# A change to a kernel

A Trainium2 kernel in raw Bass. Each change is traced through the code before it is run; then its result is given, and at the end why.

## The inputs

From the reference program:

~~~python
kernel_name = 'mk_recurrent_d1_jaxref_r8_604d7a'
~~~

The reference program's inputs, by name, type and shape:

~~~text
L0_attn_x: float32 [4, 1024, 128]
L0_attn_ln1_w: float32 [6, 128]
L0_attn_ln1_b: float32 [6, 128]
L0_attn_wq: float32 [6, 128, 128]
L0_attn_wk: float32 [6, 128, 128]
L0_attn_wv: float32 [6, 128, 128]
L0_attn_wo: float32 [6, 128, 128]
L0_attn_bo: float32 [6, 128]
L0_attn_ln2_w: float32 [6, 128]
L0_attn_ln2_b: float32 [6, 128]
L0_attn_w1: float32 [6, 128, 512]
L0_attn_w2: float32 [6, 512, 128]
L0_ffn_router_w: float32 [8, 128]
L0_ffn_router_b: float32 [8]
L0_ffn_expert_w: float32 [8, 128, 128]
L0_ffn_expert_b: float32 [8, 128]
~~~

## The kernel

This version passes the check below. Parts that the changes do not touch are left out, as marked.

~~~python
from contextlib import ExitStack
import concourse.bass as bass
from concourse import mybir
ALU = mybir.AluOpType
ACT = mybir.ActivationFunctionType
AX_X = mybir.AxisListType.X
F32 = mybir.dt.float32
F32R = mybir.dt.float32r
I32 = mybir.dt.int32
U32 = mybir.dt.uint32
BF16 = mybir.dt.bfloat16
EPS = 1e-5
SLOPE = 0.01
def build_program(nc, x_in, ln_params, wq, wk, wv, wo, bo, w1, w2, router_wT, router_b, expert_wT, expert_b, out):
    NBATCH, T, D = x_in.shape
    L = wq.shape[0]
    FF = w1.shape[2]
    E = router_wT.shape[1]
    H = 8
    DH = D // H
    P = 128
    NT = T // P
    HALF = T // 2
# ... lines 24 to 26 left out
    with ExitStack() as ctx:
# ... lines 28 to 34 left out
        psM = ps("psM", [P, T])
# ... lines 36 to 39 left out
        X = sb("X", [P, NBATCH, T])
        gate = sb("gate", [P, NBATCH, T])
        wq_all = sb("wq_all", [P, L, D])
# ... lines 43 to 47 left out
        lnp = sb("lnp", [P, 4, L])
        bo_row = sb("bo_row", [1, L, D])
# ... lines 50 to 54 left out
        minus_half = sb("minus_half", [P, NT])
        rank = sb("rank", [P, E])
        NORMS = 2 + NBATCH
        st = sb("st", [P, NORMS, NT, 6])
        sdiff = sb("sdiff", [P, NORMS, NT])
        sdev = sb("sdev", [P, NORMS, NT])
        negmean = sb("negmean", [P, NORMS, NT])
        veps = sb("veps", [P, NORMS, NT])
        rstd = sb("rstd", [P, NORMS, NT])
        shift = sb("shift", [P, NORMS, NT])
# ... lines 65 to 68 left out
        xnT = sb("xnT", [P, T])
# ... lines 70 to 74 left out
        qmax = sb("qmax", [P, NT * H])
        qsum = sb("qsum", [P, NT * H])
        qrec = sb("qrec", [P, NT * H])
        qe = sb("qe", [P, T])
        qsm = sb("qsm", [P, T])
        qsmT = sb("qsmT", [P, T])
# ... lines 81 to 98 left out
        rwT = sb("rwT", [P, E])
# ... lines 100 to 120 left out
        count = sb("count", [P, E])
# ... lines 122 to 140 left out
        bvm = sb("bvm", [P, D])
        sorted_x = nc.dram_tensor("sorted_x", [SLOTS * P, D], F32).ap()
        sorted_y = nc.dram_tensor("sorted_y", [SLOTS * P, D], F32).ap()
        expert_rows = nc.dram_tensor("expert_rows", [E, P, 2 * D], F32).ap()
# ... lines 145 to 151 left out
        def sig(name):
            if name not in S:
                S[name] = sem(name)
            return S[name]
        def wait(eng, name, value):
            if isinstance(value, int) and value <= 0:
# ... lines 158 to 163 stand in the diff
            return max(0, min(n, ITEMS - 1) - 1)
        def xh1_parts(n):
            return 2 * min(n + 1, NBATCH) + 4 * max(0, n + 1 - NBATCH)
        def in_front(n):
            return n < 2
        def bank_pair(a):
            return a[:, :, :].rearrange("p a t -> p (a t)")
        def attention_bank(n):
            return bank_pair(psH) if in_front(n) else psT[:, :]
        def there(n):
            return 0 <= n < ITEMS
        def parts(n):
            return xn2_hi[:, n % 2, :], xn2_lo[:, n % 2, :]
        def tile(a, t):
            return a[:, t * P:(t + 1) * P]
        def by_head(a):
            return a.rearrange("p (g d) -> p g d", d=DH)
        def over_head(a):
            return a.unsqueeze(2).broadcast_to([P, NT * H, DH])
# ... lines 183 to 194 left out
        def _(sp):
# ... lines 196 to 272 left out
            sp.dma_start(expert_all[:, :, 0:D], expert_wT).then_inc(sig("expert_loaded"), 16)
# ... lines 274 to 304 left out
        def _(pe):
            def transposes(dst, src):
                for t in range(NT):
                    last = nc.tensor.transpose(tile(dst, t), tile(src, t), ident[:, :])
                return last
# ... lines 310 to 313 left out
            def first_items_by_feature(b):
# ... lines 315 to 321 stand in the diff
                pe.wait_ge(sig("x0_ready"), 2 * b + half + 1)
                if half == 0:
                    wait(pe, "lg_ready", b)
                else:
                    pe.wait_ge(sig("xn0T_ready"), 2 * b + 1)
                for t in range(4):
                    last = nc.tensor.transpose(tile(psY, t), xb(gate, b, (4 * half + t) * P, P), ident[:, :])
                last.then_inc(sig("t0_done"), 1)
            def logits(b):
                pe.wait_ge(sig("router_loaded"), 32)
                pe.wait_ge(sig("xn0T_ready"), 2 * b + 2)
                for t in range(NT):
                    last = nc.tensor.matmul(psY[:, t * E:(t + 1) * E], tile(expert_tokens(b), t), rwT[:, :],
                                            start=True, stop=True)
                last.then_inc(sig("logits_done"), 1)
# ... lines 337 to 345 left out
            def turn_rows(g):
                pe.wait_ge(sig("sorted_loaded"), 16 * (GROUP + 1) * (g + 1))
                pe.wait_ge(sig("mix_ready"), FIRST + g - 1)
                for k in range(GROUP):
                    last = nc.tensor.transpose(psS[:, k * P:(k + 1) * P], xs[:, k, :], ident[:, :])
                last.then_inc(sig("xs_turned"), 1)
            def apply_expert(g):
                pe.wait_ge(sig("xsT_ready"), g + 1)
                for k in range(GROUP):
                    last = nc.tensor.matmul(psS[:, k * P:(k + 1) * P], tile(xsT, k), wb[:, k, 0:D], start=True, stop=True)
                last.then_inc(sig("ys_done"), 1)
# ... lines 357 to 360 left out
            def value_bias(l):
                if l == 0:
                    pe.wait_ge(sig("param_loaded"), 16 * 2)
# ... lines 364 to 374 left out
            def hidden(n, *chunks):
                if not there(n):
                    return
                for i in chunks:
                    half, c = i // NC, i % NC
                    if n == 0 and i == 0:
                        pe.wait_ge(sig("xnT_ready"), NBATCH)
# ... lines 382 to 386 left out
                    wait(pe, "hid_ready", NF * n + i - 1)
# ... lines 388 to 391 left out
            def output(n, *chunks):
                if not there(n):
                    return
                for i in chunks:
# ... lines 396 to 399 left out
                    if c == 0:
                        wait(pe, "y_added", 2 * n + i // NC)
                    for t in range(4):
                        last = nc.tensor.matmul(tile(psY, t), tile(hid[:, c, :], t), w2_all[:, n // NBATCH, c, :],
                                                start=(c == 0 and t == 0), stop=(c == NC - 1), skip_group_check=True)
                    last.then_inc(sig("y_done"), 1)
            def keys(n):
                if there(n):
                    pe.wait_ge(sig("xnT_ready"), n + 1)
                    if n > 0 and in_front(n - 1):
                        pe.wait_ge(sig("expkT_ready"), n)
                    else:
                        wait(pe, "x1_added", n)
                    for h in (0, 1):
                        last = nc.tensor.matmul(psT[:, h * HALF:(h + 1) * HALF], wk_all[:, n // NBATCH, :],
                                                xnT[:, h * HALF:(h + 1) * HALF], start=True, stop=True)
                    last.then_inc(sig("k_done"), 1)
# ... lines 417 to 428 stand in the diff
                    pe.wait_ge(sig("expk_ready"), n + 1)
                    transposes(psT, expk).then_inc(sig("tk_done"), 1)
            def key_sums(n):
                if there(n):
                    pe.wait_ge(sig("expkT_ready"), n + 1)
                    wait(pe, "mix_ready", n)
# ... lines 435 to 438 left out
                    for t in range(NT):
                        last = nc.tensor.matmul(psS[:, 0:D], tile(xh1[:, n % 2, :], t), tile(expkT, t),
                                                start=(t == 0), stop=(t == NT - 1))
                    last.then_inc(sig("g_done"), 1)
            def context(n):
                if there(n):
                    pe.wait_ge(sig("gT_ready"), n + 1)
                    nc.tensor.matmul(psS[:, 0:D], wv_all[:, n // NBATCH, :], gT[:, :], start=True, stop=True) \
                        .then_inc(sig("ctx_done"), 1)
            def mixing(n):
                if there(n):
# ... lines 450 to 467 stand in the diff
                    last.then_inc(sig("attn_done"), 1)
# ... lines 469 to 479 stand in the diff
            first_items_by_feature(0)
# ... lines 481 to 490 left out
            keys(1)
# ... lines 492 to 498 stand in the diff
            attention(0)
# ... lines 500 to 502 left out
            key_sums(1)
# ... lines 504 to 510 stand in the diff
            value_bias(2)
# ... lines 512 to 521 left out
            hidden(0, 1)
# ... lines 523 to 529 stand in the diff
            ranks()
# ... lines 531 to 555 left out
            context(3)
# ... lines 557 to 563 stand in the diff
            attention(3)
# ... lines 565 to 588 left out
            output(2, 5)
# ... lines 590 to 596 stand in the diff
            value_bias(5)
# ... lines 598 to 607 left out
            output(3, 3)
# ... lines 609 to 615 stand in the diff
            attention(5)
# ... lines 617 to 630 left out
            context(6)
# ... lines 632 to 638 stand in the diff
            output(4, 4)
# ... lines 640 to 656 left out
            hidden(5, 5)
# ... lines 658 to 664 stand in the diff
            queries(8)
# ... lines 666 to 681 left out
# ... lines 682 to 688 stand in the diff
# ... lines 689 to 709 left out
# ... lines 710 to 716 stand in the diff
# ... lines 717 to 736 left out
# ... lines 737 to 743 stand in the diff
# ... lines 744 to 781 left out
        def _(act):
# ... lines 783 to 803 left out
            def norm1(n, part):
                if there(n):
# ... lines 806 to 812 left out
                    for t in (2 * part, 2 * part + 1):
# ... lines 814 to 817 left out
                        last = nc.scalar.activation(tile(xh1[:, n % 2, :], t), xb(src, n % NBATCH, t * P, P),
                                                    ACT.Identity, bias=to, scale=by)
                    last.then_inc(sig("xh1_ready"), 1)
            def norm2(n, part):
                if there(n):
# ... lines 823 to 826 left out
                    for t in (2 * part, 2 * part + 1):
                        last = nc.scalar.activation(tile(xh2, t), xb(X, n % NBATCH, t * P, P), ACT.Identity,
                                                    bias=shift[:, 1, t:t + 1], scale=rstd[:, 1, t:t + 1])
                    last.then_inc(sig("xh2_ready"), 1)
            def attention_input(n):
                if there(n):
                    wait(act, "k_done", n)
                    wait(act, "q_done", n)
                    if n < NBATCH:
                        act.wait_ge(sig("t1_done"), n + 1)
                        act.wait_ge(sig("param_loaded"), 16 * 2)
                        nc.scalar.activation(xnT[:, :], bank_pair(psH), ACT.Identity, bias=param(1, n),
                                             scale=param(0, n)).then_inc(sig("xnT_ready"), 1)
                    else:
                        act.wait_ge(sig("turned1_ready"), 16 * NQ * (turned_before1(n) + 1))
                        nc.scalar.activation(natural(xnT[:, :]), by_tile(turned1[:, :]), ACT.Identity,
                                             bias=param(1, n), scale=param(0, n)).then_inc(sig("xnT_ready"), 1)
            def hidden_input(n):
                if not there(n):
                    return
                wait(act, "xn2_lo_ready", 2 * n)
# ... lines 848 to 856 left out
                wait(act, "h_done", NF * (n - 1))
                nc.scalar.activation(parts(n)[0], xn2[:, :], ACT.Copy).then_inc(sig("xn2_hi_ready"), 1)
            def exp_keys(n):
                if there(n):
                    act.wait_ge(sig("negkmax_ready"), n + 1)
                    wait(act, "tk_done", n)
                    nc.scalar.activation(expk[:, :], psT[:, :], ACT.Exp, bias=negkmax[:, n % 2:n % 2 + 1],
                                         accum_out=ksum[:, n % 2:n % 2 + 1]).then_inc(sig("expk_ready"), 1)
            def keys_by_token(n):
                if there(n):
                    act.wait_ge(sig("tk_done"), n + 1)
                    wait(act, "g_done", n)
                    nc.scalar.activation(expkT[:, :], psT[:, :], ACT.Copy).then_inc(sig("expkT_ready"), 1)
            def exp_queries(n):
# ... lines 871 to 884 stand in the diff
            act.dma_start(rb_bc[:, :], router_b.rearrange("(a e) -> a e", a=1).broadcast_to([P, E])) \
                .then_inc(sig("router_loaded"), 16)
# ... lines 887 to 893 left out
# ... lines 894 to 900 stand in the diff
# ... lines 901 to 906 left out
# ... lines 907 to 913 stand in the diff
# ... lines 914 to 922 left out
# ... lines 923 to 929 stand in the diff
# ... lines 930 to 949 left out
# ... lines 950 to 956 stand in the diff
# ... lines 957 to 973 left out
# ... lines 974 to 980 stand in the diff
# ... lines 981 to 992 left out
# ... lines 993 to 999 stand in the diff
# ... lines 1000 to 1017 left out
# ... lines 1018 to 1024 stand in the diff
# ... lines 1025 to 1036 left out
            keys_by_token(7)
# ... lines 1038 to 1044 stand in the diff
            exp_keys(8)
# ... lines 1046 to 1057 left out
            norm1(9, 2)
# ... lines 1059 to 1065 stand in the diff
                hidden_input(s - 3)
# ... lines 1067 to 1085 left out
                norm1(s, 2)
# ... lines 1087 to 1093 stand in the diff
            slope(20, 7)
# ... lines 1095 to 1108 left out
            keys_by_token(23)
# ... lines 1110 to 1116 stand in the diff
            slope(22, 1)
# ... lines 1118 to 1137 left out
        def _(dve):
            def tile_statistics(norm, name, src, tiles=range(NT)):
                for t in tiles:
                    last = nc.vector.bn_stats(st[:, norm, t, :], src(t))
                last.then_inc(sig(name + "_st"), 1)
            def token_statistics(norm, name, st_count, count):
                dve.wait_ge(sig(name + "_st"), st_count)
                nc.vector.tensor_tensor(negmean[:, norm, :], st[:, norm, :, 1], st[:, norm, :, 4], ALU.add)
                nc.vector.tensor_tensor(sdiff[:, norm, :], st[:, norm, :, 1], st[:, norm, :, 4], ALU.subtract)
                nc.vector.tensor_tensor(sdev[:, norm, :], st[:, norm, :, 2], st[:, norm, :, 5], ALU.add) \
                    .then_inc(sig(name + "_sum"), 1)
                dve.wait_ge(sig(name + "_sum"), count)
                nc.vector.tensor_tensor(sdiff[:, norm, :], sdiff[:, norm, :], sdiff[:, norm, :], ALU.mult)
                nc.vector.tensor_scalar(negmean[:, norm, :], negmean[:, norm, :], -0.5, None, ALU.mult)
                nc.vector.tensor_scalar(sdev[:, norm, :], sdev[:, norm, :], 1.0 / D, EPS, ALU.mult, ALU.add) \
                    .then_inc(sig(name + "_sq"), 1)
                dve.wait_ge(sig(name + "_sq"), count)
                nc.vector.scalar_tensor_tensor(veps[:, norm, :], sdiff[:, norm, :], 0.25, sdev[:, norm, :],
                                               ALU.mult, ALU.add).then_inc(sig(name + "_var"), 1)
            def input_statistics(b):
# ... lines 1158 to 1162 left out
                for t in range(NT):
                    last = nc.vector.bn_stats(st[:, k, t, :], xb(xraw, b, t * P, P))
# ... lines 1165 to 1181 left out
            def first_norm1_half(b):
                dve.wait_ge(sig("both_shift_ready"), b + 1)
                wait(dve, "g_done", b - 1)
                for t in range(NT // 2, NT):
                    last = nc.vector.tensor_scalar(tile(xh1[:, b % 2, :], t), xb(xraw, b, t * P, P),
# ... lines 1187 to 1189 left out
            def last_norm2_half():
# ... lines 1191 to 1193 left out
                for t in range(NT // 2, NT):
                    last = nc.vector.tensor_scalar(tile(xh2, t), xb(X, n % NBATCH, t * P, P), rstd[:, 1, t:t + 1],
# ... lines 1196 to 1304 left out
                tile_statistics(0, "ln1", lambda t: xb(X, batch, t * P, P), range(4 * half, 4 * half + 4))
# ... lines 1306 to 1319 left out
            def gated(b):
                dve.wait_ge(sig("gate_ready"), b + 1)
                dve.wait_ge(sig("y_added"), 2 * (4 * L - NBATCH + b) + 2)
                nc.vector.tensor_tensor(gate[:, b, :], gate[:, b, :], X[:, b, :], ALU.mult).then_inc(sig("gated"), 1)
            def gate_last():
# ... lines 1325 to 1328 left out
                nc.vector.tensor_tensor(X[:, b, :], gate[:, b, :], X[:, b, :], ALU.mult).then_inc(sig("gated"), 1)
            def last_output(half):
# ... lines 1331 to 1338 left out
                nc.vector.tensor_tensor(xraw[:, b, cols], xraw[:, b, cols], gate[:, b, cols], ALU.add) \
                    .then_inc(sig("last_out_ready"), 1)
            def leaky(n, *chunks):
                if there(n):
                    for i in chunks:
                        dve.wait_ge(sig("hsl_ready"), NF * n + i + 1)
                        wait(dve, "y_done", NF * n + i - 3)
                        nc.vector.tensor_tensor(hid[:, i % NC, :], psH[:, i % 2, :], hsl[:, i % 2, :], ALU.max) \
                            .then_inc(sig("hid_ready"), 1)
            def add_attention(n):
                if there(n):
                    dve.wait_ge(sig("attn_done"), n + 1)
# ... lines 1351 to 1353 left out
                    nc.vector.tensor_tensor(X[:, n % NBATCH, :], before[:, n % NBATCH, :], attention_bank(n), ALU.add) \
                        .then_inc(sig("x1_added"), 1)
# ... lines 1356 to 1373 stand in the diff
                    dve.wait_ge(sig("xh1_ready"), xh1_parts(n))
                    wait(dve, "through1_ready", 16 * k)
                    if k == 0:
                        dve.wait_ge(sig("rows_zeroed"), 16 * (SLOTS // NT))
                    nc.vector.transpose(blocks1[:, :], by_block(xh1[:, n % 2, :])).then_inc(sig("blocks1_ready"), 1)
            def blocks_of_norm2(n):
                if there(n) and 0 < n < ITEMS - 1:
                    k = turned_before2(n)
                    dve.wait_ge(sig("xh2_ready"), 4 * (n + 1))
                    wait(dve, "through2_ready", 16 * k)
# ... lines 1384 to 1386 left out
            def key_maxima(n):
                if there(n):
# ... lines 1389 to 1403 stand in the diff
                    nc.vector.tensor_reduce(qsum[:, :], by_head(qe[:, :]), AX_X, ALU.add) \
# ... lines 1405 to 1411 left out
            def scale_key_sums(n):
                if there(n):
                    dve.wait_ge(sig("g_done"), n + 1)
                    nc.vector.tensor_scalar(gT[:, :], psS[:, 0:D], param(0, n), None, ALU.mult) \
# ... lines 1416 to 1423 left out
            def finish_mix(n):
                if there(n):
# ... lines 1426 to 1429 left out
                    wait(dve, "attn_done", n)
                    nc.vector.scalar_tensor_tensor(mix[:, :], psS[:, 0:D], krec[:, 0:1], bias[:, n // NBATCH, :],
                                                   ALU.mult, ALU.add).then_inc(sig("mix_ready"), 1)
# ... lines 1433 to 1435 left out
            def value_bias(l):
# ... lines 1437 to 1439 left out
                nc.vector.tensor_scalar(bvm[:, :], eighths[:, :], psS[:, 0:1], None, ALU.mult) \
                    .then_inc(sig("bv_ready"), 1)
            def output_bias(l):
                dve.wait_ge(sig("bias_done"), l + 1)
                nc.vector.tensor_copy(bias[:, l, :], psS[:, 0:D]).then_inc(sig("bias_ready"), 1)
# ... lines 1445 to 1452 left out
            first_norm1_half(1)
# ... lines 1454 to 1460 stand in the diff
            sum_reciprocals(0)
# ... lines 1462 to 1471 stand in the diff
            query_sums(1)
# ... lines 1473 to 1475 left out
            first_norm1_half(3)
# ... lines 1477 to 1484 stand in the diff
            output_bias(2)
# ... lines 1486 to 1494 left out
            blocks_of_norm2(1)
# ... lines 1496 to 1501 stand in the diff
            leaky(0, 4)
# ... lines 1503 to 1513 left out
            statistics1(4, 1)
# ... lines 1515 to 1521 stand in the diff
            scale_key_sums(3)
# ... lines 1523 to 1529 left out
            leaky(1, 6)
# ... lines 1531 to 1536 stand in the diff
            statistics2(3)
# ... lines 1538 to 1544 left out
            variances1(5)
# ... lines 1546 to 1552 stand in the diff
            query_sums(4)
# ... lines 1554 to 1563 left out
            finish_mix(4)
# ... lines 1565 to 1576 stand in the diff
            query_sums(5)
# ... lines 1578 to 1585 left out
            statistics1(7, 0)
# ... lines 1587 to 1596 stand in the diff
            blocks_of_norm2(5)
# ... lines 1598 to 1615 left out
            finish_mix(6)
# ... lines 1617 to 1628 stand in the diff
            sum_reciprocals(7)
# ... lines 1630 to 1634 left out
            finish_mix(7)
# ... lines 1636 to 1645 stand in the diff
            variances1(9)
# ... lines 1647 to 1658 left out
            def slot(s):
                add_y(s - 4, 0)
                statistics1(s, 0)
                if s % NBATCH == 3 and s < ITEMS:
# ... lines 1663 to 1668 stand in the diff
                statistics1(s, 1)
                if group_of(s) is not None:
                    expert_bias(group_of(s))
                leaky(s - 3, 0)
# ... lines 1673 to 1679 stand in the diff
                query_sums(s - 1)
# ... lines 1681 to 1688 left out
                slot(s)
# ... lines 1690 to 1695 stand in the diff
            add_y(20, 1)
# ... lines 1697 to 1703 stand in the diff
            query_sums(23)
# ... lines 1705 to 1710 left out
# ... lines 1711 to 1716 stand in the diff
# ... lines 1717 to 1741 left out
        def _(pool):
# ... lines 1743 to 1770 left out
            def half_negative():
# ... lines 1772 to 1779 stand in the diff
                nc.gpsimd.tensor_tensor(shift[:, norm, :], negmean[:, norm, :], rstd[:, norm, :], ALU.mult) \
                    .then_inc(sig(name + "_shift"), 1)
            def first_deviations(b):
# ... lines 1783 to 1785 left out
                nc.gpsimd.tensor_tensor(both_rstd[:, b, :], both_var[:, b, :], minus_half[:, :], ALU.pow) \
                    .then_inc(sig("both_rstd_ready"), 1)
                pool.wait_ge(sig("both_rstd_ready"), b + 1)
                nc.gpsimd.tensor_tensor(both_shift[:, b, :], negmean[:, 2 + b, :], both_rstd[:, b, :], ALU.mult) \
                    .then_inc(sig("both_shift_ready"), 1)
            def input_deviations(b):
                pool.wait_ge(sig("in_var"), b + 1)
                nc.gpsimd.tensor_tensor(rstd[:, 2 + b, :], veps[:, 2 + b, :], minus_half[:, :], ALU.pow) \
                    .then_inc(sig("in_rstd"), 1)
                pool.wait_ge(sig("in_rstd"), b + 1)
                nc.gpsimd.tensor_tensor(shift[:, 2 + b, :], negmean[:, 2 + b, :], rstd[:, 2 + b, :], ALU.mult) \
                    .then_inc(sig("in_shift"), 1)
            def normalise_input(b, half):
                pool.wait_ge(sig("in_shift"), b + 1)
                for t in range(half * NT // 2, (half + 1) * NT // 2):
                    last = nc.gpsimd.tensor_scalar(xb(gate, b, t * P, P), xb(xraw, b, t * P, P),
                                                   rstd[:, 2 + b, t:t + 1], shift[:, 2 + b, t:t + 1],
                                                   ALU.mult, ALU.add)
                last.then_inc(sig("x0_ready"), 1)
            def scatter(tiles):
                pool.wait_ge(sig("row_ready"), 1)
                pool.wait_ge(sig("x0_ready"), 2 * NBATCH)
                pool.wait_ge(sig("rows_zeroed"), 16 * (SLOTS // NT))
# ... lines 1809 to 1812 left out
            def gather(tiles):
                pool.wait_ge(sig("sorted_rows_out"), 16 * (NGROUP + 1))
                for u in tiles:
                    nc.gpsimd.indirect_dma_start(xb(gate, u // NT, (u % NT) * P, P), None, sorted_y,
                                                 bass.IndirectOffsetOnAxis(row_index[:, u:u + 1], 0)) \
                        .then_inc(sig(f"gathered_{u // NT}"), 16)
            def weigh(b):
                pool.wait_ge(sig(f"gathered_{b}"), 16 * NT)
                pool.wait_ge(sig("top_weight_ready"), 1)
                by_tile = gate[:, b, :].rearrange("p (t d) -> p t d", d=D)
                nc.gpsimd.tensor_tensor(by_tile, by_tile,
                                        top_weight[:, b * NT:(b + 1) * NT].unsqueeze(2).broadcast_to([P, NT, D]),
                                        ALU.mult).then_inc(sig("weighted"), 1)
            def split_w1(l):
                pool.wait_ge(sig("w1_hi_ready"), l + 1)
                nc.gpsimd.tensor_tensor(w1_lo[:, :, :], w1_all[:, l, :].rearrange("p (m c) -> p c m", c=NC),
                                        w1_hi[:, :, :].bitcast(F32), ALU.subtract).then_inc(sig("w1_staged"), 1)
            def low_part(n, half):
                if there(n):
                    pool.wait_ge(sig("xn2_hi_ready"), n + 1)
                    cols = slice(half * HALF, (half + 1) * HALF)
                    hi, lo = parts(n)
                    nc.gpsimd.tensor_tensor(lo[:, cols], xn2[:, cols], hi[:, cols].bitcast(F32), ALU.subtract) \
                        .then_inc(sig("xn2_lo_ready"), 1)
# ... lines 1837 to 1853 stand in the diff
# ... lines 1854 to 1857 left out
            def add_last_input():
                pool.wait_ge(sig("gated"), 3)
                nc.gpsimd.tensor_tensor(xraw[:, NBATCH - 1, :], xraw[:, NBATCH - 1, :], X[:, NBATCH - 1, :], ALU.add) \
                    .then_inc(sig("input_gated"), 1)
            def add_input(b, count):
                pool.wait_ge(sig("gated"), count)
                nc.gpsimd.tensor_tensor(xraw[:, b, :], xraw[:, b, :], gate[:, b, :], ALU.add) \
# ... lines 1865 to 1876 left out
# ... lines 1877 to 1882 stand in the diff
            normalise_input(2, 0)
# ... lines 1884 to 1889 stand in the diff
# ... lines 1890 to 1892 left out
# ... lines 1893 to 1903 stand in the diff
# ... lines 1904 to 1906 left out
# ... lines 1907 to 1912 stand in the diff
            deviations1(6)
            move_rows(7, 0)
# ... lines 1915 to 1920 stand in the diff
            deviations2(5)
            low_part(4, 0)
# ... lines 1923 to 1928 stand in the diff
            move_rows(8, 1)
            move_rows(8, 2)
# ... lines 1931 to 1936 stand in the diff
            low_part(6, 0)
# ... lines 1938 to 1943 stand in the diff
            def slot(s):
# ... lines 1945 to 1951 left out
# ... lines 1952 to 1957 stand in the diff
# ... lines 1958 to 1964 left out
# ... lines 1965 to 1970 stand in the diff
# ... lines 1971 to 2007 left out
~~~

## The check

Each version is built for the chip and then run in the instruction-level simulator with its race detector on. The run must end, and the outputs must be finite and agree with the reference within bounds. A version can fail by a data race, a semaphore race, a deadlock, NaN or inf, wrong values, a read of memory that it has not written, or a refusal by the build. The simulator fills memory that was never written with NaN and refuses most reads of bytes that still belong to an earlier tile. The race detector takes semaphore waits and drains, with what follows from them, as order. Queue order serves between TensorE's matmuls and transposes, except in the row-tile case below; on another engine it does not order a compute instruction's write after an earlier compute instruction's read, whatever the distance. It also counts as data races, when nothing orders them, two engines on one PSUM bank and 32-partition quadrant, reads included; two matmuls from different row tiles of one tiling mode into one bank and quadrant; and two Pool instructions in which different Q7 cores both read or both write the same 16 partitions, the cores being counted from each operand's start partition. A wait on an engine's compute instruction covers its earlier compute instructions. Most reads of SBUF or PSUM bytes last written under another tensor's name are refused, padding included.

## Change 1, to the kernel above

~~~diff
--- before.py
+++ after.py
@@ -158,6 +158,18 @@
                 return
             eng.wait_ge(sig(name), value)
         ITEMS = NBATCH * L
+        STATS_FIRST, STATS_END = 10, 19
+        DIFF_FIRST, DIFF_END = 4, 24
+        def pool_makes_statistics(n):
+            return STATS_FIRST <= n < STATS_END
+        def pool_subtracts_maxima(n):
+            return DIFF_FIRST <= n < DIFF_END
+        def by_pool(n):
+            return max(0, min(n, STATS_END) - STATS_FIRST)
+        def by_vector2(n):
+            return n - by_pool(n)
+        def by_vector1(n):
+            return turned_before1(n) - by_pool(n)
         def turned_before1(n):
             return max(0, min(n, ITEMS) - NBATCH)
         def turned_before2(n):
@@ -315,7 +327,6 @@
                 pe.wait_ge(sig("xh1_ready"), xh1_parts(b))
                 pe.wait_ge(sig("xh1_half_ready"), b + 1)
                 wait(pe, "xnT_ready", b)
-                wait(pe, "qsmT_ready", b - 1)
                 wait(pe, "x1_added", b - 1)
                 transposes(bank_pair(psH), xh1[:, b % 2, :]).then_inc(sig("t1_done"), 1)
             def normalised_tiles(b, half):
@@ -417,12 +428,12 @@
             def queries(n):
                 if there(n):
                     pe.wait_ge(sig("xnT_ready"), n + 1)
-                    wait(pe, "qe_ready", n)
+                    wait(pe, "q_turned", n)
                     if n == 3:
                         pe.wait_ge(sig("place_step"), 2)
-                    for t in range(NT):
-                        last = nc.tensor.matmul(tile(psM, t), tile(xnT, t), wq_all[:, n // NBATCH, :],
-                                                start=True, stop=True)
+                    for h in (0, 1):
+                        last = nc.tensor.matmul(psM[:, h * HALF:(h + 1) * HALF], wq_all[:, n // NBATCH, :],
+                                                xnT[:, h * HALF:(h + 1) * HALF], start=True, stop=True)
                     last.then_inc(sig("q_done"), 1)
             def keys_by_token(n):
                 if there(n):
@@ -450,18 +461,12 @@
                     pe.wait_ge(sig("ctx_ready"), n + 1)
                     nc.tensor.matmul(psS[:, 0:D], ctxT[:, :], wo_all[:, n // NBATCH, :], start=True, stop=True) \
                         .then_inc(sig("mix_done"), 1)
-            def queries_by_feature(n):
-                if there(n):
-                    pe.wait_ge(sig("qsm_ready"), n + 1)
-                    if in_front(n):
-                        pe.wait_ge(sig("xnT_ready"), n + 2)
-                    else:
-                        pe.wait_ge(sig("expkT_ready"), n + 1)
-                    transposes(attention_bank(n), qsm).then_inc(sig("tq_done"), 1)
             def attention(n):
                 if there(n):
                     pe.wait_ge(sig("mix_ready"), n + 1)
                     pe.wait_ge(sig("qsmT_ready"), n + 1)
+                    if not in_front(n):
+                        pe.wait_ge(sig("expkT_ready"), n + 1)
                     for t in range(NT):
                         last = nc.tensor.matmul(tile(attention_bank(n), t), tile(qsmT, t), mix[:, :],
                                                 start=True, stop=True)
@@ -469,11 +474,11 @@
             def norm2_by_feature(n):
                 if n == 0:
                     pe.wait_ge(sig("xh2_ready"), 4)
-                    pe.wait_ge(sig("qe_ready"), 3)
+                    pe.wait_ge(sig("q_turned"), 3)
                 else:
                     pe.wait_ge(sig("xh2_ready"), 4 * n + 2)
                     pe.wait_ge(sig("last_xh2_ready"), 1)
-                    pe.wait_ge(sig("qe_ready"), n + 1)
+                    pe.wait_ge(sig("q_turned"), n + 1)
                 transposes(psM, xh2).then_inc(sig("t2_done"), 1)
             warm_up()
             value_bias(0)
@@ -492,7 +497,6 @@
             context(0)
             queries(1)
             mixing(0)
-            queries_by_feature(0)
             normalised_tiles(1, 1)
             keys_by_token(1)
             value_bias(1)
@@ -504,7 +508,6 @@
             keys(2)
             context(1)
             queries(2)
-            queries_by_feature(1)
             mixing(1)
             normalised_tiles(2, 0)
             keys_by_token(2)
@@ -523,7 +526,6 @@
             context(2)
             logits(3)
             mixing(2)
-            queries_by_feature(2)
             hidden(0, 2)
             hidden(0, 3)
             attention(2)
@@ -557,7 +559,6 @@
             output(1, 2)
             hidden(1, 5)
             hidden(1, 6)
-            queries_by_feature(3)
             mixing(3)
             output(1, 3)
             value_bias(4)
@@ -590,7 +591,6 @@
             output(2, 6)
             output(2, 7)
             mixing(4)
-            queries_by_feature(4)
             hidden(3, 0)
             hidden(3, 1)
             attention(4)
@@ -609,7 +609,6 @@
             key_sums(5)
             hidden(3, 5)
             context(5)
-            queries_by_feature(5)
             mixing(5)
             hidden(3, 6)
             hidden(3, 7)
@@ -632,7 +631,6 @@
             hidden(4, 4)
             hidden(4, 5)
             output(4, 2)
-            queries_by_feature(6)
             output(4, 3)
             hidden(4, 6)
             hidden(4, 7)
@@ -658,7 +656,6 @@
             key_sums(7)
             hidden(5, 6)
             context(7)
-            queries_by_feature(7)
             mixing(7)
             hidden(5, 7)
             attention(7)
@@ -682,7 +679,6 @@
             mixing(8)
             hidden(6, 5)
             output(6, 3)
-            queries_by_feature(8)
             hidden(6, 6)
             hidden(6, 7)
             def slot(s):
@@ -710,7 +706,6 @@
                 context(s - 1)
                 hidden(s - 3, 5)
                 output(s - 3, 3)
-                queries_by_feature(s - 1)
                 mixing(s - 1)
                 hidden(s - 3, 6)
                 hidden(s - 3, 7)
@@ -737,7 +732,6 @@
             key_sums(23)
             hidden(21, 6)
             context(23)
-            queries_by_feature(23)
             mixing(23)
             hidden(21, 7)
             attention(23)
@@ -871,14 +865,6 @@
                 if there(n):
                     act.wait_ge(sig("qe_ready"), n + 1)
                     nc.scalar.activation(qe[:, :], qe[:, :], ACT.Exp).then_inc(sig("expq_ready"), 1)
-            def queries_by_feature(n):
-                if there(n):
-                    act.wait_ge(sig("tq_done"), n + 1)
-                    wait(act, "attn_done", n)
-                    nc.scalar.activation(qsmT[:, :], attention_bank(n), ACT.Copy).then_inc(sig("qsmT_ready"), 1)
-            act.dma_start(rwT[:, :], router_wT).then_inc(sig("router_loaded"), 16)
-            act.dma_start(lnp[:, :, :], ln_params).then_inc(sig("param_loaded"), 16)
-            act.dma_start(bo_row[:, :, :], bo.rearrange("l (a d) -> a l d", a=1)).then_inc(sig("param_loaded"), 16)
             norm1(0, 0)
             norm1(0, 1)
             attention_input(0)
@@ -894,7 +880,6 @@
             exp_queries(0)
             feature_major(1, 0)
             exp_keys(1)
-            queries_by_feature(0)
             norm1(2, 0)
             feature_major(1, 1)
             norm1(2, 1)
@@ -907,7 +892,6 @@
             norm2(0, 1)
             norm2(0, 2)
             exp_keys(2)
-            queries_by_feature(1)
             norm2(0, 3)
             feature_major(2, 0)
             keys_by_token(2)
@@ -923,7 +907,6 @@
             slope(0, 1)
             norm2(1, 2)
             norm2(1, 3)
-            queries_by_feature(2)
             slope(0, 2)
             slope(0, 3)
             slope(0, 4)
@@ -950,7 +933,6 @@
             slope(1, 5)
             router_exponentials()
             slope(1, 6)
-            queries_by_feature(3)
             hidden_input(2)
             slope(1, 7)
             attention_input(4)
@@ -974,7 +956,6 @@
             slope(2, 6)
             slope(2, 7)
             hidden_input(3)
-            queries_by_feature(4)
             slope(3, 0)
             slope(3, 1)
             attention_input(5)
@@ -993,7 +974,6 @@
             norm2(4, 3)
             slope(3, 4)
             slope(3, 5)
-            queries_by_feature(5)
             slope(3, 6)
             slope(3, 7)
             attention_input(6)
@@ -1018,7 +998,6 @@
             hidden_input(5)
             slope(4, 6)
             slope(4, 7)
-            queries_by_feature(6)
             slope(5, 0)
             slope(5, 1)
             slope(5, 2)
@@ -1038,7 +1017,6 @@
             norm2(6, 3)
             slope(5, 5)
             slope(5, 6)
-            queries_by_feature(7)
             slope(5, 7)
             attention_input(8)
             hidden_input(6)
@@ -1059,7 +1037,6 @@
             norm1(9, 3)
             slope(6, 4)
             slope(6, 5)
-            queries_by_feature(8)
             def slot(s):
                 slope(s - 4, 6)
                 slope(s - 4, 7)
@@ -1087,7 +1064,6 @@
                 norm1(s, 3)
                 slope(s - 3, 4)
                 slope(s - 3, 5)
-                queries_by_feature(s - 1)
             for s in range(10, 24):
                 slot(s)
             slope(20, 6)
@@ -1110,7 +1086,6 @@
             slope(21, 4)
             slope(21, 5)
             slope(21, 6)
-            queries_by_feature(23)
             slope(21, 7)
             hidden_input(22)
             slope(22, 0)
@@ -1356,18 +1331,21 @@
             def statistics2(n):
                 if there(n):
                     dve.wait_ge(sig("x1_added"), n + 1)
+                    wait(dve, "ln2_shift", n)
                     tile_statistics(1, "ln2", lambda t: xb(X, n % NBATCH, t * P, P))
-                    wait(dve, "ln2_shift", n)
-                    token_statistics(1, "ln2", n + 1, n + 1)
+                    if not pool_makes_statistics(n):
+                        token_statistics(1, "ln2", n + 1, by_vector2(n) + 1)
             def statistics1(n, half):
                 if there(n) and n >= NBATCH:
                     wait(dve, "y_added", 2 * (n - NBATCH) + half + 1)
+                    wait(dve, "ln1_shift", turned_before1(n))
                     norm1_half(n % NBATCH, half)
             def variances1(n):
                 if there(n) and n >= NBATCH:
                     k = turned_before1(n)
                     wait(dve, "ln1_shift", k)
-                    token_statistics(0, "ln1", 2 * k + 2, k + 1)
+                    if not pool_makes_statistics(n):
+                        token_statistics(0, "ln1", 2 * k + 2, by_vector1(n) + 1)
             def blocks_of_norm1(n):
                 if there(n) and n >= NBATCH:
                     k = turned_before1(n)
@@ -1389,15 +1367,27 @@
                     dve.wait_ge(sig("k_done"), n + 1)
                     nc.vector.tensor_reduce(negkmax[:, n % 2:n % 2 + 1], psT[:, :], AX_X, ALU.max, negate=True) \
                         .then_inc(sig("negkmax_ready"), 1)
+            def query_blocks(n):
+                if there(n):
+                    dve.wait_ge(sig("q_done"), n + 1)
+                    wait(dve, "qsm_ready", n)
+                    nc.vector.transpose(qe[:, :], psM[:, :]).then_inc(sig("q_turned"), 1)
             def query_maxima(n):
                 if there(n):
-                    dve.wait_ge(sig("q_done"), n + 1)
-                    nc.vector.tensor_reduce(qmax[:, :], by_head(psM[:, :]), AX_X, ALU.max) \
+                    dve.wait_ge(sig("q_turned"), n + 1)
+                    wait(dve, "qe_ready", n)
+                    nc.vector.tensor_reduce(qmax[:, :], by_head(qe[:, :]), AX_X, ALU.max) \
                         .then_inc(sig("qmax_ready"), 1)
+            def query_differences(n):
+                if there(n) and not pool_subtracts_maxima(n):
                     dve.wait_ge(sig("qmax_ready"), n + 1)
-                    wait(dve, "qsm_ready", n)
-                    nc.vector.tensor_tensor(by_head(qe[:, :]), by_head(psM[:, :]), over_head(qmax[:, :]),
+                    nc.vector.tensor_tensor(by_head(qe[:, :]), by_head(qe[:, :]), over_head(qmax[:, :]),
                                             ALU.subtract).then_inc(sig("qe_ready"), 1)
+            def queries_by_feature(n):
+                if there(n):
+                    dve.wait_ge(sig("qsm_ready"), n + 1)
+                    wait(dve, "attn_done", n)
+                    nc.vector.transpose(qsmT[:, :], qsm[:, :]).then_inc(sig("qsmT_ready"), 1)
             def query_sums(n):
                 if there(n):
                     dve.wait_ge(sig("expq_ready"), n + 1)
@@ -1454,7 +1444,9 @@
             key_maxima(0)
             output_bias(0)
             input_statistics(3)
+            query_blocks(0)
             query_maxima(0)
+            query_differences(0)
             take_logits(0)
             scale_key_sums(0)
             query_sums(0)
@@ -1462,10 +1454,13 @@
             mask_context(0)
             key_maxima(1)
             finish_mix(0)
+            query_blocks(1)
             query_maxima(1)
+            query_differences(1)
             stage_w1(0)
             value_bias(1)
             first_norm1_half(2)
+            queries_by_feature(0)
             add_attention(0)
             output_bias(1)
             statistics2(0)
@@ -1477,8 +1472,11 @@
             mask_context(1)
             take_logits(1)
             finish_mix(1)
+            query_blocks(2)
             query_maxima(2)
+            query_differences(2)
             value_bias(2)
+            queries_by_feature(1)
             add_attention(1)
             statistics2(1)
             take_logits(2)
@@ -1496,6 +1494,7 @@
             route()
             leaky(0, 2)
             leaky(0, 3)
+            queries_by_feature(2)
             add_attention(2)
             value_bias(3)
             statistics2(2)
@@ -1515,7 +1514,9 @@
             leaky(1, 0)
             variances1(4)
             leaky(1, 1)
+            query_blocks(3)
             query_maxima(3)
+            query_differences(3)
             leaky(1, 2)
             leaky(1, 3)
             query_sums(3)
@@ -1531,6 +1532,7 @@
             first_rows()
             value_bias(4)
             add_y(1, 0)
+            queries_by_feature(3)
             add_attention(3)
             output_bias(4)
             leaky(1, 7)
@@ -1546,7 +1548,9 @@
             blocks_of_norm2(3)
             leaky(2, 2)
             leaky(2, 3)
+            query_blocks(4)
             query_maxima(4)
+            query_differences(4)
             leaky(2, 4)
             leaky(2, 5)
             add_y(2, 0)
@@ -1565,12 +1569,15 @@
             variances1(6)
             leaky(3, 0)
             leaky(3, 1)
+            queries_by_feature(4)
             add_attention(4)
             statistics2(4)
             key_maxima(5)
             blocks_of_norm1(6)
             leaky(3, 2)
+            query_blocks(5)
             query_maxima(5)
+            query_differences(5)
             value_bias(5)
             leaky(3, 3)
             output_bias(5)
@@ -1587,10 +1594,13 @@
             stage_w1(1)
             leaky(3, 6)
             leaky(3, 7)
+            queries_by_feature(5)
             add_attention(5)
             statistics2(5)
             key_maxima(6)
+            query_blocks(6)
             query_maxima(6)
+            query_differences(6)
             add_y(3, 1)
             statistics1(7, 1)
             variances1(7)
@@ -1617,12 +1627,15 @@
             add_y(4, 1)
             statistics1(8, 1)
             variances1(8)
+            queries_by_feature(6)
             add_attention(6)
             leaky(5, 2)
             statistics2(6)
             key_maxima(7)
             blocks_of_norm1(8)
+            query_blocks(7)
             query_maxima(7)
+            query_differences(7)
             leaky(5, 3)
             leaky(5, 4)
             query_sums(7)
@@ -1636,10 +1649,13 @@
             statistics1(9, 0)
             leaky(5, 6)
             leaky(5, 7)
+            queries_by_feature(7)
             add_attention(7)
             statistics2(7)
             key_maxima(8)
+            query_blocks(8)
             query_maxima(8)
+            query_differences(8)
             add_y(5, 1)
             statistics1(9, 1)
             leaky(6, 0)
@@ -1663,6 +1679,7 @@
                     stage_w1(s // NBATCH)
                 leaky(s - 4, 6)
                 leaky(s - 4, 7)
+                queries_by_feature(s - 2)
                 add_attention(s - 2)
                 statistics2(s - 2)
                 add_y(s - 4, 1)
@@ -1673,7 +1690,9 @@
                 variances1(s)
                 key_maxima(s - 1)
                 leaky(s - 3, 1)
+                query_blocks(s - 1)
                 query_maxima(s - 1)
+                query_differences(s - 1)
                 blocks_of_norm2(s - 2)
                 leaky(s - 3, 2)
                 leaky(s - 3, 3)
@@ -1690,6 +1709,7 @@
             add_y(20, 0)
             leaky(20, 6)
             leaky(20, 7)
+            queries_by_feature(22)
             add_attention(22)
             statistics2(22)
             leaky(21, 0)
@@ -1697,7 +1717,9 @@
             gated(0)
             leaky(21, 1)
             leaky(21, 2)
+            query_blocks(23)
             query_maxima(23)
+            query_differences(23)
             key_maxima(23)
             blocks_of_norm2(22)
             leaky(21, 3)
@@ -1711,6 +1733,7 @@
             leaky(21, 6)
             finish_mix(23)
             leaky(21, 7)
+            queries_by_feature(23)
             add_attention(23)
             statistics2(23)
             leaky(22, 0)
@@ -1772,8 +1795,30 @@
                 nc.gpsimd.memset(minus_half[:, :], -0.5).then_inc(sig("minus_half_ready"), 1)
             def no_rows():
                 nc.gpsimd.memset(zeros[:, :], 0.0).then_inc(sig("zeros_ready"), 1)
-            def reciprocal_deviations(norm, name, count):
-                pool.wait_ge(sig(name + "_var"), count)
+            def small_statistics(norm, name, st_count, count):
+                pool.wait_ge(sig(name + "_st"), st_count)
+                nc.gpsimd.tensor_tensor(negmean[:, norm, :], st[:, norm, :, 1], st[:, norm, :, 4], ALU.add)
+                nc.gpsimd.tensor_tensor(sdiff[:, norm, :], st[:, norm, :, 1], st[:, norm, :, 4], ALU.subtract)
+                nc.gpsimd.tensor_tensor(sdev[:, norm, :], st[:, norm, :, 2], st[:, norm, :, 5], ALU.add) \
+                    .then_inc(sig(name + "_psum"), 1)
+                pool.wait_ge(sig(name + "_psum"), count)
+                nc.gpsimd.tensor_tensor(sdiff[:, norm, :], sdiff[:, norm, :], sdiff[:, norm, :], ALU.mult)
+                nc.gpsimd.tensor_scalar(negmean[:, norm, :], negmean[:, norm, :], -1.0, None, ALU.mult)
+                nc.gpsimd.tensor_scalar(sdev[:, norm, :], sdev[:, norm, :], 4.0 / D, 4.0 * EPS, ALU.mult, ALU.add) \
+                    .then_inc(sig(name + "_psq"), 1)
+                pool.wait_ge(sig(name + "_psq"), count)
+                nc.gpsimd.tensor_tensor(veps[:, norm, :], sdiff[:, norm, :], sdev[:, norm, :], ALU.add) \
+                    .then_inc(sig(name + "_pvar"), 1)
+            def reciprocal_half_deviations(norm, name, pcount, count):
+                pool.wait_ge(sig(name + "_pvar"), pcount)
+                nc.gpsimd.tensor_tensor(veps[:, norm, :], veps[:, norm, :], minus_half[:, :], ALU.pow) \
+                    .then_inc(sig(name + "_rstd"), 1)
+                pool.wait_ge(sig(name + "_rstd"), count)
+                nc.gpsimd.tensor_tensor(shift[:, norm, :], negmean[:, norm, :], veps[:, norm, :], ALU.mult)
+                nc.gpsimd.tensor_scalar(rstd[:, norm, :], veps[:, norm, :], 2.0, None, ALU.mult) \
+                    .then_inc(sig(name + "_shift"), 1)
+            def reciprocal_deviations(norm, name, var_count, count):
+                pool.wait_ge(sig(name + "_var"), var_count)
                 nc.gpsimd.tensor_tensor(rstd[:, norm, :], veps[:, norm, :], minus_half[:, :], ALU.pow) \
                     .then_inc(sig(name + "_rstd"), 1)
                 pool.wait_ge(sig(name + "_rstd"), count)
@@ -1837,17 +1882,30 @@
             def deviations2(n):
                 if there(n):
                     wait(pool, "xh2_ready", 4 * n)
-                    reciprocal_deviations(1, "ln2", n + 1)
+                    if pool_makes_statistics(n):
+                        small_statistics(1, "ln2", n + 1, by_pool(n) + 1)
+                        reciprocal_half_deviations(1, "ln2", by_pool(n) + 1, n + 1)
+                    else:
+                        reciprocal_deviations(1, "ln2", by_vector2(n) + 1, n + 1)
             def deviations1(n):
                 if there(n) and n >= NBATCH:
                     k = turned_before1(n)
                     if k > 0:
                         pool.wait_ge(sig("xh1_ready"), xh1_parts(n - 1))
-                    reciprocal_deviations(0, "ln1", k + 1)
+                    if pool_makes_statistics(n):
+                        small_statistics(0, "ln1", 2 * k + 2, by_pool(n) + 1)
+                        reciprocal_half_deviations(0, "ln1", by_pool(n) + 1, k + 1)
+                    else:
+                        reciprocal_deviations(0, "ln1", by_vector1(n) + 1, k + 1)
+            def query_differences(n):
+                if there(n) and pool_subtracts_maxima(n):
+                    pool.wait_ge(sig("qmax_ready"), n + 1)
+                    nc.gpsimd.tensor_tensor(by_head(qe[:, :]), by_head(qe[:, :]), over_head(qmax[:, :]),
+                                            ALU.subtract).then_inc(sig("qe_ready"), 1)
             def scale_queries(n):
                 if there(n):
                     pool.wait_ge(sig("qrec_ready"), n + 1)
-                    wait(pool, "tq_done", n)
+                    wait(pool, "qsmT_ready", n)
                     nc.gpsimd.tensor_tensor(by_head(qsm[:, :]), by_head(qe[:, :]), over_head(qrec[:, :]), ALU.mult) \
                         .then_inc(sig("qsm_ready"), 1)
             def move_rows(s, quarter):
@@ -1877,6 +1935,7 @@
             normalise_input(1, 0)
             normalise_input(1, 1)
             input_deviations(2)
+            query_differences(0)
             scale_queries(0)
             rows_of_tiles()
             first_deviations(2)
@@ -1884,6 +1943,7 @@
             normalise_input(2, 1)
             first_deviations(3)
             deviations2(0)
+            query_differences(1)
             scale_queries(1)
             input_deviations(3)
             normalise_input(3, 0)
@@ -1893,11 +1953,13 @@
             deviations2(1)
             low_part(0, 0)
             low_part(0, 1)
+            query_differences(2)
             scale_queries(2)
             deviations2(2)
             low_part(1, 0)
             deviations1(4)
             low_part(1, 1)
+            query_differences(3)
             scale_queries(3)
             low_part(2, 0)
             deviations2(3)
@@ -1907,6 +1969,7 @@
             move_rows(6, 1)
             move_rows(6, 2)
             move_rows(6, 3)
+            query_differences(4)
             scale_queries(4)
             low_part(3, 0)
             low_part(3, 1)
@@ -1915,6 +1978,7 @@
             deviations2(4)
             move_rows(7, 1)
             move_rows(7, 2)
+            query_differences(5)
             scale_queries(5)
             move_rows(7, 3)
             split_w1(1)
@@ -1923,6 +1987,7 @@
             move_rows(8, 0)
             deviations1(7)
             low_part(4, 1)
+            query_differences(6)
             scale_queries(6)
             low_part(5, 0)
             low_part(5, 1)
@@ -1931,6 +1996,7 @@
             deviations1(8)
             move_rows(8, 3)
             deviations2(6)
+            query_differences(7)
             scale_queries(7)
             move_rows(9, 0)
             deviations2(7)
@@ -1938,6 +2004,7 @@
             move_rows(9, 1)
             deviations1(9)
             low_part(6, 1)
+            query_differences(8)
             scale_queries(8)
             move_rows(9, 2)
             move_rows(9, 3)
@@ -1952,6 +2019,7 @@
                 move_rows(s, 2)
                 move_rows(s, 3)
                 deviations1(s)
+                query_differences(s - 1)
                 scale_queries(s - 1)
                 if s == ITEMS - 1:
                     weigh(0)
@@ -1965,6 +2033,7 @@
             move_rows(24, 1)
             weigh(2)
             add_input(0, 1)
+            query_differences(23)
             scale_queries(23)
             low_part(22, 0)
             low_part(22, 1)
~~~

### Trace

1. The hunks, in order.
- 158: adds the ranges STATS 10..18 and DIFF 4..23, plus the counters by_pool, by_vector1 and by_vector2.
- 315: drops PE's `qsmT_ready` wait before the transposes into psH.
- 417: PE `queries` now writes psM feature-major in two 512-column matmuls and waits on `q_turned`.
- 450: PE `queries_by_feature` goes. `attention` gains an `expkT_ready` wait for n >= 2.
- 469: `norm2_by_feature` waits on `q_turned` (psM).
- 492 to 737: the eleven PE call-site hunks of `queries_by_feature` go.
- 871: the ScalarE `queries_by_feature` goes, and with it three DMA starts, into rwT (`router_loaded`), lnp and bo_row (`param_loaded`).
- 894 to 1110: ScalarE calls of `queries_by_feature` go.
- 1356: DVE statistics are skipped for 10..18, and `ln1_shift`/`ln2_shift` waits move earlier.
- 1389: DVE gets `query_blocks` (psM to qe), `query_maxima` on qe, `query_differences`, and `queries_by_feature` (qsm to qsmT).
- 1454 to 1711: DVE calls of these.
- 1772: Pool gets `small_statistics` and `reciprocal_half_deviations` (negmean, sdiff, sdev, veps, rstd, shift; `_psum`, `_psq`, `_pvar`).
- 1837: Pool deviations branch, Pool `query_differences`, and `scale_queries` waits on `qsmT_ready`.
- 1877 to 1970 and the tail: Pool calls of `query_differences`.

2. Counters. For n=4, by_vector1 = 0-0, so the wait is 1. For n=9 it is 5+1=6. For n=10, Pool's count is 0+1. For n=19, by_pool=9, so by_vector1=15-9=6 and the wait is 7, the next DVE variance after the six of n=4..9. by_vector2(19)=10, wait 11, after ten of n=0..9. The counts close.

3. Statistics arithmetic. Pool forms veps = sdiff² + 4·sdev/D + 4·EPS, four times the DVE value 0.25·sdiff² + sdev/D + EPS. Its power -0.5 is rstd/2. negmean is minus the sum of the two means, so the shift is (-sum)(rstd/2), equal to (-sum/2)·rstd. `rstd = 2.0 * veps` restores the factor. The values agree.

4. Statistics buffers. Could DVE overwrite st while Pool reads it? `statistics2(11)` waits `ln2_shift` >= 11, which Pool posts after item 10. For ln1, `statistics1(n, half)` waits `turned_before1(n)`, and variance k=6 at n=10 posts the seventh shift. The same waits protect DVE's later writes of negmean and sdiff at n=19. Pool's first ln2 write at n=10 follows `ln2_st` >= 11, which covers earlier DVE work.

5. psM layout. `wq_all[:, l, :]` as stationary and 512 columns of xnT as moving give [D, 512] fp32, exactly one bank. Two halves fill psM [128, 1024]. The Trainium skill on VectorE states that its transpose is 32×32 blocks only: qe[32a+i, 32b+j] = psM[32a+j, 32b+i]. So one partition holds a token and its 32 features of block a. The T free columns hold 64 groups for `[P, NT * H]`, so DH=16 and D=128. Each group of 16 is one head of one token. Softmax per head is right, and the second block transpose restores features by tokens for qsmT. `tile(qsmT, t)` is then the right stationary operand.

6. qe reuse. `query_blocks(n)` waits `qsm_ready` n, Pool's last read of qe. `query_maxima(n)` waits `qe_ready` n, so Pool has finished with qmax. `query_differences` works in place after `qmax_ready`. PE refills psM after `q_turned`. qsmT is rewritten after `attn_done` n. These close.

7. Attention banks. The removed PE wait `xnT_ready` n+2 protected psH for n<2. Does anything replace it? `keys(1)` precedes `attention(0)` and waits `xnT_ready` >= 2. `keys(2)` precedes `attention(1)` and waits 3. For n>=2 the added `expkT_ready` wait is n+1. DVE's `first_norm1_half(2)` stands before `queries_by_feature(0)` and waits only `g_done` >= 1, from `key_sums(0)`, so PE at `attention(0)` is not caught in a ring there.

8. The three DMA starts removed in hunk 871. The hunk header is -871,14 +865,6: eight lines go, five of the function body and three DMAs:
`act.dma_start(rwT[:, :], router_wT).then_inc(sig("router_loaded"), 16)`,
`act.dma_start(lnp[:, :, :], ln_params).then_inc(sig("param_loaded"), 16)`,
and the bo_row load with `param_loaded` 16. Are they issued again elsewhere? No added line of the diff contains a `dma_start`. Left-out lines are the same before and after, so they cannot be the replacements.

9. Who waits? ScalarE `attention_input(0)` has `act.wait_ge(sig("param_loaded"), 16 * 2)`. PE `value_bias(0)` has `pe.wait_ge(sig("param_loaded"), 16 * 2)`. Before, lnp and bo_row gave exactly 32. Could an unseen third load of 16 exist? Then 32 would have been reachable without one of these two, a mixed completion that the passing version would hardly survive. Even one unseen load leaves 16 of 32. The same holds for `router_loaded`: rwT 16 plus `rb_bc` 16 gave 32 for `pe.wait_ge(sig("router_loaded"), 32)`. Now rb_bc alone gives 16.

10. Consequence by hand. PE runs `warm_up`, then `value_bias(0)`, and stops at `param_loaded` >= 32 with the value at 0. ScalarE does `norm1(0, 0)` and `norm1(0, 1)`, then stops in `attention_input(0)` on the same semaphore at the latest. The remaining rb_bc DMA stands behind that call on the ScalarE queue. `xnT_ready` never rises, so `q_done` and `k_done` stay 0, and DVE and Pool stop as well. lnp, rwT and bo_row are unwritten, but the printed reads of lnp for scale and bias stand behind the wait that never passes, so an unwritten read is not reached first on the printed lines.

11. Weighing. The transposed query path and Pool statistics hold together on the printed lines. The missing loads are certain on every schedule: 32 is demanded and nothing printed supplies it. The forecast is a hang at the first parameter wait. The residual doubt is a build refusal of the new DVE transpose out of PSUM, for which the Trainium skill states no prohibition for fp32, or an unseen load.

Verdict before the run: it deadlocks (chance of passing: 3 in 100).

### Result

The version deadlocked.

~~~text
DeadlockException: Deadlock detected!
simulate(): machine quiescent with 29 timeline(s) still parked — deadlock:
  core 0 I-1130: parked on SemWait { wait: SyncWait { sync_type: semaphore, id: 128, ant_name: Some("param_loaded"), wait_mode: sem_ge_imm, wait_value: Some(32), wait_reg: None }, receive_overhead_ns: 12 }
  core 0 I-4289: parked on SemWait { wait: SyncWait { sync_type: semaphore, id: 132, ant_name: Some("t1_done"), wait_mode: sem_ge_imm, wait_value: Some(1), wait_reg: None }, receive_overhead_ns: 4 }
  core 0 I-6183: parked on SemWait { wait: SyncWait { sync_type: semaphore, id: 129, ant_name: Some("bv_done"), wait_mode: sem_ge_imm, wait_value: Some(1), wait_reg: None }, receive_overhead_ns: 7 }
[cut]
~~~

## Trying a fix

Step 8 found this fault. I-1130 is the wait for `param_loaded` at 32 that step 9 quotes from PE's `value_bias(0)`. I-4289 waits for `t1_done` at 1, likely ScalarE in `attention_input(0)`; I-6183 waits for `bv_done` at 1. The list is cut. The repair must restore all three loads.

~~~diff
--- before.py
+++ after.py
@@ -866,4 +866,7 @@
                     act.wait_ge(sig("qe_ready"), n + 1)
                     nc.scalar.activation(qe[:, :], qe[:, :], ACT.Exp).then_inc(sig("expq_ready"), 1)
+            act.dma_start(rwT[:, :], router_wT).then_inc(sig("router_loaded"), 16)
+            act.dma_start(lnp[:, :, :], ln_params).then_inc(sig("param_loaded"), 16)
+            act.dma_start(bo_row[:, :, :], bo.rearrange("l (a d) -> a l d", a=1)).then_inc(sig("param_loaded"), 16)
             norm1(0, 0)
             norm1(0, 1)
~~~

The lnp and bo_row loads bring `param_loaded` to 32 with no wait of their own in front, and rwT with rb_bc brings `router_loaded` to 32. Placed before `norm1(0, 0)`, they stand where the passing kernel had them. The remaining risk is a fault that the early stop hid, such as a ring among the new DVE and Pool calls or a race on `qe`. The printed waits on `qe`, `qmax`, `qsmT` and `psM` close by hand. Chance of passing: 86 in 100.

The patched version passed the check.

The run confirms that restoring the three loads removes the deadlock and that no second fault stood behind it in this check; the patched version was not run on a chip. The patch cures the fault, adds no wait and keeps all of the change's new work on the Vector engine and Pool. The reading of `t1_done` as ScalarE's and the forecast's risks were marked as likely or open. The three lines were tested only together.

## Why change 1 failed

The deciding rule is that a `wait_ge` passes only when the increments reach its value. It comes from the code and the message. Before the change, the lnp and bo_row loads supplied both the data and the 32 for `param_loaded`, and the rwT load together with rb_bc did so for `router_loaded`.

The Trainium skill's page on debugging hangs lists unsatisfiable semaphore waits as a cause of hangs, so a chip would hang as well (not run).

The trace in hindsight. The trace's forecast was right. Step 8 decided it, with steps 9 and 10 supplying the arithmetic and the order.

Step 5 is false in "one partition holds a token and its 32 features": a row of qe has 1024 columns in 32 blocks, so it holds 32 tokens with 32 features each, two heads per token, which gives the 64 groups.

Step 7 is false in "waits only `g_done` >= 1": `first_norm1_half(2)` also waits for `both_shift_ready` >= 3.

Step 1 is inexact in "`ln1_shift`/`ln2_shift` waits move earlier": only the `ln2_shift` wait moves. An `ln1_shift` wait is added in `statistics1`, and the one in `variances1` stays. Its "DVE statistics are skipped for 10..18" is also inexact: only `token_statistics` is skipped there, and the Vector engine still runs `bn_stats` for these items.

Step 7 places `keys(2)` before `attention(1)`, whose call is left out. Step 9's "exactly 32" and step 10's "value at 0" rest on there being no unseen load.

The patched version settles step 11's doubt about the transpose out of PSUM and the remaining doubts on the query path, for this check.

To carry over. When a change deletes lines, look among them for any that raise a semaphore, such as top-level `dma_start` lines next to a deleted helper, and add up the increments left for each such semaphore against its waits.
